# A change to a kernel

A Trainium2 kernel in raw Bass. Each change is traced through the code before it is run; then its result is given, and at the end why.

## The inputs

The reference program's inputs, by name, type and shape:

~~~text
x: float32 [8, 128, 256]
ctx_2048: float32 [8, 128, 256]
L0_attn_norm_w: float32 [256]
L0_attn_wq: float32 [2048, 256]
L0_attn_wk: float32 [2048, 256]
L0_attn_wv: float32 [2048, 256]
L0_attn_wo: float32 [256, 2048]
L0_attn_qA: float32 [16, 256]
L0_attn_qB: float32 [2048, 16]
L0_attn_kA: float32 [16, 256]
L0_attn_kB: float32 [2048, 16]
L0_attn_vA: float32 [16, 256]
L0_attn_vB: float32 [2048, 16]
L0_attn_oA: float32 [16, 2048]
L0_attn_oB: float32 [256, 16]
L0_xattn_time_decay: float32 [256]
L0_xattn_time_first: float32 [256]
L0_ffn_gate_cp: float32 [2033]
L0_ffn_up_cp: float32 [2033]
L0_ffn_down_cp: float32 [2033]
~~~

## The kernel

This version passes the check below. Parts that the changes do not touch are left out, as marked.

~~~python
from contextlib import ExitStack
import concourse.bass as bass
from concourse import mybir
F32 = mybir.dt.float32
F32R = mybir.dt.float32r
BF16 = mybir.dt.bfloat16
I32 = mybir.dt.int32
ALU = mybir.AluOpType
ACT = mybir.ActivationFunctionType
AX = mybir.AxisListType
P = 128
B, T, D = 8, 128, 256
H, DH = 16, 128
RANK = 16
WINDOW = 64
INTER = 1024
PAIRS = H // 2
GROUPS = 2
GB = B // GROUPS
GT = GB * T
DC = D // P
UNITS = PAIRS * GROUPS * 2
IB = INTER // P
CHUNK = 256
COLUMNS = D * INTER // P
RMS_EPS = 1e-6
LN_EPS = 1e-5
LORA_SCALE = 1.0 / RANK
NO_STATE = -1e38
FORGET = -2e38
MASKED = -3e38
RING = 4
BLK_Q0, BLK_K0, BLK_LV = 0, 1, 2
BLK_Q1, BLK_K1, BLK_V0 = 3, 4, 5
BLK_Q2, BLK_K2, BLK_LWO, BLK_GEN = 7, 8, 9, 10
BLK_LQK0, BLK_Q3, BLK_K3, BLK_V1, BLK_LQK1 = 13, 14, 15, 16, 18
PAIR_BLOCKS = 19
FIRST_BLOCKS = 4
BLK_Q = [BLK_Q0, BLK_Q1, BLK_Q2, BLK_Q3]
BLK_K = [BLK_K0, BLK_K1, BLK_K2, BLK_K3]
MID = {BLK_Q0: 0, BLK_K0: 1, BLK_Q1: 2, BLK_K1: 3, BLK_Q2: 4, BLK_K2: 5, BLK_GEN: 6, BLK_GEN + 1: 7,
       BLK_GEN + 2: 8, BLK_Q3: 9, BLK_K3: 10}
PAIR_MIDS = 11
CHUNKS = GROUPS * DC
FIRST_MIDS = 2
def block_at(p, k):
    if isinstance(p, int) and p == PAIRS - 1 and k > BLK_LQK0:
        k -= 1
    return FIRST_BLOCKS + PAIR_BLOCKS * p + k
def mid_at(p, k):
    return FIRST_MIDS + PAIR_MIDS * p + MID[k]
def bank_user_before(p, k):
    if k >= RING:
        return block_at(p, k - RING)
    if isinstance(p, int) and p == 0:
        return [2, 0, 1, 3][k]
    return block_at(p - 1, {0: BLK_V1, 1: BLK_V1 + 1, 2: BLK_LQK1, 3: BLK_K3}[k])
def wait_for(engine, sem, count):
    if isinstance(count, int) and count <= 0:
        return
    engine.wait_ge(sem, count)
def decoder_layer(nc, x, ctx_t, small, consts, lora_a, lora_b, w_qkv, w_o, knots, spline, piece, out):
    with ExitStack() as stack:
        def sb(name, shape, dt=F32):
            return stack.enter_context(nc.sbuf_tensor(name, shape, dt))
        def ps(name):
            return stack.enter_context(nc.psum_tensor(name, [P, 512], F32))
        def sem(name):
            return stack.enter_context(nc.semaphore(name))
# ... lines 70 to 82 left out
        lb = sb("lb", [96, 3 * D], F32R)
        w_raw = sb("w_raw", [P, 3, 512])
        wo_raw = sb("wo_raw", [P, 512])
        w_sum = sb("w_sum", [P, 2, 512])
# ... lines 87 to 128 left out
        la_raw = scan_bufs[0:96, 0:2, :].rearrange("p a n -> p (a n)")[:, 0:4 * D].rearrange("p (k n) -> p k n", k=4)
        raw_part = [w_raw[:, n, :].rearrange("p (b t) -> p b t", b=GB) for n in range(3)]
        out_gap, e_old, e_new = [q_t[0], raw_part[0]], [q_t[1], raw_part[1]], [k_t[0], raw_part[2]]
        state_gap = [v_now[1][:, 2 * n:2 * n + 2, :].rearrange("p a n -> p (a n)").rearrange("p (b t) -> p b t", b=GB)
# ... lines 133 to 146 left out
        got_ident, got_cst = sem("got_ident"), sem("got_cst")
        got_lb, got_w, got_wo = sem("got_lb"), sem("got_w"), sem("got_wo")
        got_knots, got_tab, got_second, got_v = sem("got_knots"), sem("got_tab"), sem("got_second"), sem("got_v")
        stored = sem("stored")
# ... lines 151 to 165 left out
        ot_full, ot_hi_ready, ot_ready = sem("ot_full"), sem("ot_hi_ready"), sem("ot_ready")
        wo_full, acc_added = sem("wo_full"), sem("acc_added")
        stats_step, stats_ready, ln_step, ln_inv_ready, ln_ready = (
            sem("stats_step"), sem("stats_ready"), sem("ln_step"), sem("ln_inv_ready"), sem("ln_ready"))
# ... lines 170 to 187 left out
        def weight_views(w, p, part):
            if w < 2:
                dst = fw[w][part][:, bass.ds(CHUNK * p, CHUNK)].rearrange("p (h i) -> p h i", h=DC)
                return dst, made[:, w, :].rearrange("p (i h) -> p h i", h=DC)
            per = CHUNK // IB
            dst = fw[w][part][:, :].rearrange("p (i h) -> p i h", i=IB)[:, :, bass.ds(per * p, per)]
            return dst, made[:, w, :].rearrange("p (h i) -> p i h", i=IB)
        block = stack.enter_context(nc.Block())
        @block.sync
        def _(sp):
            def three_times(dst, src):
                for n in range(3):
                    ins = sp.dma_start(dst[32 * n:32 * n + 32], src)
                    yield ins
            def load_lora_b(e):
                for ins in three_times(lb_raw, lora_b[bass.ds(e, 1), :, :].rearrange("a r n -> (a r) n")):
                    ins.then_inc(got_lb, 16)
            def load_w(p):
                sp.dma_start(w_raw[:, :, :].rearrange("p k n -> p (k n)"),
                             w_qkv[bass.ds(p, 1), :, :].rearrange("a p n -> (a p) n")).then_inc(got_w, 16)
            def load_wo(p):
                sp.dma_start(wo_raw[:, :], w_o[bass.ds(p, 1), :, :].rearrange("a p n -> (a p) n")
                             ).then_inc(got_wo, 16)
            def load_spline(p):
                sp.dma_start(knot_rows[:, :], knots[bass.ds(p, 1), :, :].rearrange("a p n -> (a p) n")
                             ).then_inc(got_knots, 16)
                for n in range(3):
                    sp.dma_start(spline_tab[32 * n:32 * n + 32, :, :].rearrange("p k n -> p (k n)"),
                                 spline[bass.ds(p, 1), :, :].rearrange("a p n -> (a p) n")).then_inc(got_tab, 16)
            def load_piece(p):
                sp.dma_start(second[:, :], piece[bass.ds(p, 1), :, :].rearrange("a p n -> (a p) n")
                             ).then_inc(got_second, 16)
# ... lines 220 to 234 left out
            with sp.Fori(0, PAIRS - 1) as i:
                sp.wait_ge(blk_free, block_at(i, BLK_LV) + 1)
                load_w(i + 1)
                sp.wait_ge(coef_made, i + 1)
                load_spline(i + 1)
                sp.wait_ge(lb_ready, i + 2)
                load_lora_b(i + 2)
                sp.wait_ge(blk_free, block_at(i, BLK_LWO) + 1)
                load_wo(i + 1)
                sp.wait_ge(blk_free, block_at(i, BLK_GEN + 2) + 1)
                load_piece(i + 1)
            out_view = out.rearrange("b t d -> t b d")
# ... lines 247 to 250 left out
        @block.tensor
        def _(pe):
            def product(dst, lhs, rhs, first, last):
                (lh, ll), (rh, rl) = lhs, rhs
                pe.matmul(dst, lh, rh, start=first, stop=False, skip_group_check=True)
                pe.matmul(dst, lh, rl, start=False, stop=False, skip_group_check=True)
                return pe.matmul(dst, ll, rh, start=False, stop=last, skip_group_check=True)
            def bank_for(p, k):
                wait_for(pe, blk_free, bank_user_before(p, k) + 1)
                return ring[k % RING]
            def lora_qk(p, hh, k):
                bank = bank_for(p, k)
                for m in range(2):
                    for dc in range(DC):
                        n = 2 * m + dc
                        mm = pe.matmul(bank[:, P * n:P * n + P], la[:, m, P * dc:P * dc + P],
                                       lb[:, P * hh:P * hh + P], start=True, stop=True)
                mm.then_inc(blk_full, 1)
            def lora_v(p):
                bank = bank_for(p, BLK_LV)
                for dc in range(DC):
                    mm = pe.matmul(bank[:, 256 * dc:256 * dc + 256], la[:, 2, P * dc:P * dc + P],
                                   lb[:, 256:512], start=True, stop=True)
                mm.then_inc(blk_full, 1)
            def lora_o(p):
                wait_for(pe, lb_ready, p + 2)
                bank = bank_for(p, BLK_LWO)
                for hh in range(2):
                    mm = pe.matmul(bank[:, 256 * hh:256 * hh + 256], lb[:, 512 + P * hh:512 + P * hh + P],
                                   la[:, 3, :], start=True, stop=True)
                mm.then_inc(blk_full, 1)
            def project(p, c, m):
                g, hh = c // 2, c % 2
                wait_for(pe, w_ready, 4 * p + 1 + hh)
                bank = bank_for(p, (BLK_Q, BLK_K)[m][c])
                cols = slice(GT * g, GT * g + GT)
                for dc in range(DC):
                    w = [wqk[hh][part][:, 2 * m + dc, :] for part in range(2)]
                    mm = product(bank[:, :], w, (xt_hi[:, dc, cols], xt_lo[:, dc, cols]), dc == 0, dc == DC - 1)
                mm.then_inc(blk_full, 1)
            def values(p, g):
                wait_for(pe, w_ready, 4 * p + 3)
                for j in range(2):
                    bank = bank_for(p, (BLK_V0, BLK_V1)[g] + j)
                    for n in range(2):
                        b = GB * g + 2 * j + n
                        for dc in range(DC):
                            xs = [t[:, dc, T * b:T * b + T] for t in (xt_hi, xt_lo)]
                            mm = product(bank[:, 256 * n:256 * n + 256], xs, [wv[part][:, dc, :] for part in range(2)],
                                         dc == 0, dc == DC - 1)
                    mm.then_inc(blk_full, 1)
            def spline_weights(p, w):
                wait_for(pe, coef_ready, p + 1)
                bank = bank_for(p, BLK_GEN + w)
                pe.matmul(bank[:, :], phi[0:96, w, :], coef_hi[:, :, :].rearrange("p a n -> p (a n)"),
                          start=True, stop=False)
                pe.matmul(bank[:, :], phi[0:96, w, :], coef_lo[:, :, :].rearrange("p a n -> p (a n)"),
                          start=False, stop=True).then_inc(blk_full, 1)
            def scores(u, par):
                wait_for(pe, q_ready, u + 1)
                wait_for(pe, k_ready, u + 1)
                wait_for(pe, masked, u)
                for b in range(GB):
                    mm = pe.matmul(s_bank[:, T * b:T * b + T], q_t[par][:, b, :], k_t[par][:, b, :],
                                   start=True, stop=True)
                mm.then_inc(scores_ready, 1)
            def turn_probs(u, par):
                wait_for(pe, prob_ready, u + 1)
                wait_for(pe, ot_ready, u)
                for b in range(GB):
                    mm = pe.transpose(to_bank[:, T * b:T * b + T], prob[par][:, b, :], ident)
                mm.then_inc(pt_full, 1)
            def probs_v(u, p, c):
                g, hh = c // 2, c % 2
                wait_for(pe, pt_ready, u + 1)
                wait_for(pe, blk_free, block_at(p, (BLK_V0, BLK_V1)[g] + 1) + 1)
                for b in range(GB):
                    mm = pe.matmul(to_bank[:, T * b:T * b + T], v_now[g][:, b, DH * hh:DH * hh + DH], pt[:, b, :],
                                   start=True, stop=True)
                mm.then_inc(ot_full, 1)
            def out_project(u, p, c):
                g, hh = c // 2, c % 2
                wait_for(pe, ot_ready, u + 1)
                if hh == 0:
                    wait_for(pe, w_ready, 4 * p + 4)
                    wait_for(pe, acc_added, 1 + 4 * p + 2 * g)
                for b in range(GB):
                    o = (ot_hi[:, b, :], ot_lo[:, b, :])
                    mm = product(wo_bank[b // 2][:, 256 * (b % 2):256 * (b % 2) + 256], o,
                                 [wo[part][:, hh, :] for part in range(2)], hh == 0 and b % 2 == 0, hh == 1)
                mm.then_inc(wo_full, 1)
            def slot(s, p, c):
                static = isinstance(s, int)
                active = not static or s < UNITS
                if active:
                    project(p, c, 0)
                    project(p, c, 1)
                if not static or 0 <= s - 1 < UNITS:
                    scores(s - 1, (c + 1) % 2)
                if not static or 0 <= s - 2 < UNITS:
                    turn_probs(s - 2, c % 2)
                if not static or 0 <= s - 3 < UNITS:
                    out_project(s - 3, p - (c < 3), (c + 1) % 4)
                if active:
                    if c == 0:
                        lora_v(p)
                    if c == 1:
                        values(p, 0)
                    if c == 2:
                        lora_o(p)
                        spline_weights(p, 0)
                        spline_weights(p, 1)
                    if c == 3:
                        values(p, 1)
                        if not static or p + 1 < PAIRS:
                            lora_qk(p, 1, BLK_LQK1)
                if not static or 0 <= s - 2 < UNITS:
                    probs_v(s - 2, p - (c < 2), (c + 2) % 4)
                if active and c == 2:
                    spline_weights(p, 2)
                    if not static or p + 1 < PAIRS:
                        lora_qk(p, 0, BLK_LQK0)
            pe.wait_ge(la_ready, 1)
            pe.wait_ge(lb_ready, 1)
            for hh in range(2):
                for m in range(2):
                    for dc in range(DC):
                        n = 2 * m + dc
                        mm = pe.matmul(ring[1 + hh][:, P * n:P * n + P], la[:, m, P * dc:P * dc + P],
                                       lb[:, P * hh:P * hh + P], start=True, stop=True)
                mm.then_inc(blk_full, 1)
            def x_to_features(g, banks, full):
                for dc in range(DC):
                    for j in range(GB):
                        b = GB * g + j
                        wait_for(pe, x_normed, b + 1)
                        mm = pe.transpose(banks[dc][:, T * j:T * j + T], acc[:, b, P * dc:P * dc + P], ident)
                    mm.then_inc(full, 1)
            pe.wait_ge(got_ident, 16)
            x_to_features(0, (ring[0], ring[3]), blk_full)
            pe.wait_ge(blk_free, 4)
            slot(0, 0, 0)
            x_to_features(1, wo_bank, xt1_full)
            pe.wait_ge(phi_cast, 1)
            slot(1, 0, 1)
            pe.wait_ge(xt1_ready, DC)
            slot(2, 0, 2)
            slot(3, 0, 3)
            with pe.Fori(1, PAIRS - 1) as pair:
                for c in range(4):
                    slot(4 * pair + c, pair, c)
            for s in range(UNITS - 4, UNITS + 2):
                slot(s, s // 4, s % 4)
            def x1_to_channels(g):
                wait_for(pe, ln_ready, GB * (g + 1))
                wait_for(pe, blk_free, block_at(PAIRS - 1, BLK_V1 + 1) + 1)
                for c in range(DC):
                    for j in range(GB):
                        mm = pe.transpose(x1_bank[g][c][:, T * j:T * j + T],
                                          x_raw[:, GB * g + j, P * c:P * c + P], ident)
                    mm.then_inc(x1t_full, 1)
            def y_to_tokens(g):
                wait_for(pe, y_ready, DC * (g + 1))
                if g == 0:
                    wait_for(pe, masked, UNITS)
                    wait_for(pe, ot_ready, UNITS)
                for j, bank in enumerate((s_bank, to_bank)):
                    for n in range(2):
                        b = 2 * j + n
                        for c in range(DC):
                            mm = pe.transpose(bank[:, 256 * n + P * c:256 * n + P * c + P], y_t[c][:, b, :], ident)
                    mm.then_inc(y_full, 1)
            def x2_to_features(g):
                wait_for(pe, ln_ready, GB * (2 + g + 1))
                for c, bank in enumerate((s_bank, to_bank)):
                    for j in range(GB):
                        mm = pe.transpose(bank[:, T * j:T * j + T], x_raw[:, GB * g + j, P * c:P * c + P], ident)
                    mm.then_inc(x2t_full, 1)
            def down(g, ib):
                n = IB * g + ib
                wait_for(pe, inner_ready, n + 1)
                if ib == 0:
                    wait_for(pe, acc_added if g == 0 else down_added, 1 + 4 * PAIRS if g == 0 else 2 * g)
                for b in range(GB):
                    a = [part[:, b, :] for part in inner_parts[n % 2]]
                    mm = product(wo_bank[b // 2][:, 256 * (b % 2):256 * (b % 2) + 256], a,
                                 [fw[2][part][:, 256 * ib:256 * ib + 256] for part in range(2)],
                                 ib == 0 and b % 2 == 0, ib == IB - 1)
                mm.then_inc(down_full, 1)
            def ffn(g, after_up, after_down):
# ... lines 441 to 461 left out
            x1_to_channels(0)
            slot(UNITS + 2, PAIRS, 2)
            y_to_tokens(0)
            x1_to_channels(1)
# ... lines 466 to 470 left out
        def _(act):
            copy = nc.scalar.activation
            def halves(p, c, m):
                k = (BLK_Q, BLK_K)[m][c]
                s = 4 * p + c
                wait_for(act, blk_full, block_at(p, k) + 1)
                wait_for(act, (q_ready, k_ready)[m], s)
                bank = ring[k % RING]
                flat = turned[m][:, :, :].rearrange("p b t -> p (b t)")
                copy(flat[0:64, :], bank[64:128, :], ACT.Copy)
                copy(flat[64:128, :], bank[0:64, :], ACT.Copy).then_inc(blk_mid, 1)
            def high_weights(n_parity, dst, free):
                wait_for(act, blk_free, free)
                copy(dst, w_sum[:, n_parity, :], ACT.Copy).then_inc(w_hi_ready, 1)
            def lora_high(e):
                wait_for(act, got_lb, 48 * (e + 1))
                copy(lb[:, :], lb_raw[:, :], ACT.Copy).then_inc(lb_hi_ready, 1)
            def flat3(t):
                return t.rearrange("p a b -> p (a b)")
            def exponentials(u, par):
                wait_for(act, max_ready, u + 1)
                wait_for(act, inv_ready, u)
                for b in range(GB):
                    ins = copy(prob[par][:, b, :], prob[par][:, b, :], ACT.Exp,
                               bias=neg_max[:, b:b + 1], scale=1.0, accum_out=row_sum[:, b:b + 1])
                ins.then_inc(exp_ready, 1)
            def first_piece(p, w):
                k = BLK_GEN + w
                wait_for(act, blk_full, block_at(p, k) + 1)
                wait_for(act, fw_ready, 3 * p - 2 + w)
                copy(made[:, w, :], ring[k % RING][:, 0:CHUNK], ACT.Copy).then_inc(blk_mid, 1)
            def high_spline(p, w):
                wait_for(act, blk_free, block_at(p, BLK_GEN + w) + 1)
                dst, src = weight_views(w, p, 0)
                copy(dst, src, ACT.Copy).then_inc(fw_hi_ready, 1)
            def high_out(u):
                wait_for(act, ot_full, u + 1)
                wait_for(act, wo_full, u)
                copy(flat3(ot_hi[:, :, :]), to_bank[:, :], ACT.Copy).then_inc(ot_hi_ready, 1)
            def slot(s, p, c):
                static = isinstance(s, int)
                active = not static or s < UNITS
                if active:
                    halves(p, c, 0)
                    halves(p, c, 1)
                if not static or 0 <= s - 2 < UNITS:
                    wait_for(act, pt_full, s - 1)
                    wait_for(act, ot_full, s - 2)
                    copy(flat3(pt[:, :, :]), to_bank[:, :], ACT.Copy).then_inc(pt_ready, 1)
                if not static or 0 <= s - 1 < UNITS:
                    exponentials(s - 1, (c + 1) % 2)
                if active and c == 0:
                    wait_for(act, blk_full, block_at(p, BLK_LV) + 1)
                    high_weights(0, flat3(wv[0][:, :, :]), block_at(p, BLK_LV) + 1)
                if active and c == 1:
                    wait_for(act, blk_full, block_at(p, BLK_LV) + 1)
                    lora_high(p + 1)
                    wait_for(act, coef_made, p + 1)
                    if not static or p > 0:
                        wait_for(act, blk_full, block_at(p, BLK_GEN + 2) + 1 - PAIR_BLOCKS)
                    copy(flat3(coef_hi[:, :, :]), flat3(coef[:, :, :]), ACT.Copy).then_inc(coef_hi_ready, 1)
                if active and c == 2:
                    first_piece(p, 0)
                    first_piece(p, 1)
                    wait_for(act, blk_full, block_at(p, BLK_LWO) + 1)
                    wait_for(act, wo_full, 4 * p)
                    high_weights(1, flat3(wo[0][:, :, :]), block_at(p, BLK_LWO) + 1)
                    first_piece(p, 2)
                if not static or 0 <= s - 2 < UNITS:
                    high_out(s - 2)
                if c == 3 and (not static or p + 1 < PAIRS):
                    wait_for(act, blk_full, block_at(p, BLK_LQK1) + 1)
                    high_weights(1, flat3(wqk[1][0][:, :, :]), block_at(p, BLK_LQK1) + 1)
                if active and c == 2:
                    for w in range(3):
                        high_spline(p, w)
                    if not static or p + 1 < PAIRS:
                        wait_for(act, blk_full, block_at(p, BLK_LQK0) + 1)
                        high_weights(0, flat3(wqk[0][0][:, :, :]), block_at(p, BLK_LQK0) + 1)
            act.dma_start(cst[:, 0:2, :], consts[:, 0:2, :]).then_inc(got_ident, 16)
            act.dma_start(sm[:, :, :], small).then_inc(got_small, 16)
# ... lines 552 to 555 left out
            def sum_squares(g):
                wait_for(act, (got_x0, got_x1)[g], 16)
                for b in range(GB * g, GB * g + GB):
                    if b:
                        act.wait_ge(squared, b)
                    copy(squares[:, :], x_raw[:, b, :], ACT.Square, accum_out=sum_sq[:, b:b + 1]).then_inc(squared, 1)
            def x_high(g, banks, full, full_before, ready):
                act.wait_ge(got_small, 16)
                for dc in range(DC):
                    act.wait_ge(full, full_before + dc + 1)
                    copy(xt_hi[:, dc, GT * g:GT * g + GT], banks[dc][:, :], ACT.Copy, scale=sm[:, 0, dc:dc + 1]
                         ).then_inc(ready, 1)
# ... lines 568 to 575 left out
            copy(decay[:, :], sm[:, 1, :], ACT.Exp).then_inc(decay_exp, 1)
            slot(0, 0, 0)
            x_high(1, wo_bank, xt1_full, 0, xt1_hi_ready)
            for s in range(1, 4):
                slot(s, 0, s)
            with act.Fori(1, PAIRS - 1) as pair:
                for c in range(4):
                    slot(4 * pair + c, pair, c)
            for s in range(UNITS - 4, UNITS + 2):
                slot(s, s // 4, s % 4)
            def copy_k(n):
                g, c = n // DC, n % DC
                wait_for(act, x1t_full, n + 1)
                wait_for(act, exts_set, 5)
                wait_for(act, out_gap_ready, n - 1)
                wait_for(act, state_gap_ready, n - 1)
                copy(k_ext[n % 2][:, :, 1:], x1_bank[g][c][:, :].rearrange("p (b t) -> p b t", b=GB), ACT.Copy
                     ).then_inc(k_copied, 1)
            def exponential(n, buf, argument, ready, scale=1.0):
                wait_for(act, argument, n + 1)
                copy(buf, buf, ACT.Exp, scale=scale).then_inc(ready, 1)
            def exp_keep(n):
                exponential(n, keep[:, :, 1:], keep_arg, keep_ready)
            def exp_add_k(n):
                wait_for(act, state_gap_ready, n + 1)
                wait_for(act, add_v_ready, n)
                wait_for(act, bb_ready, n)
                copy(add_k[:, :, 1:], state_gap[n % 2], ACT.Relu).then_inc(add_k_arg, 1)
                exponential(n, add_k[:, :, 1:], add_k_arg, add_k_ready, scale=-1.0)
            def exp_old(n):
                wait_for(act, out_gap_ready, n + 1)
                wait_for(act, den_old_ready, n - 1)
                wait_for(act, num_old_ready, n - 1)
                copy(e_old[n % 2][:, :, :], out_gap[n % 2][:, :, :], ACT.Relu).then_inc(e_old_arg, 1)
                exponential(n, e_old[n % 2][:, :, :], e_old_arg, e_old_ready, scale=-1.0)
            def exp_new(n):
                exponential(n, e_new[n % 2][:, :, :], e_new_arg, e_new_ready)
            def x2_high(g):
                for c, bank in enumerate((s_bank, to_bank)):
                    wait_for(act, x2t_full, DC * g + c + 1)
                    copy(xt_hi[:, c, GT * g:GT * g + GT], bank[:, :], ACT.Copy).then_inc(x2t_hi, 1)
            def ffn(g, between):
                def high(n):
                    wait_for(act, up_used, n + 1)
                    wait_for(act, down_full, n - 1)
                    copy(flat3(inner_parts[n % 2][0][:, :, :]), flat3(gated[n % 2][:, :, :]), ACT.Copy
                         ).then_inc(inner_hi_ready, 1)
                for ib in range(IB):
                    n = IB * g + ib
                    wait_for(act, gate_full, n + 1)
                    wait_for(act, gate_used, n - 1)
                    copy(flat3(th[n % 2]), ring[2 * (n % 2)][:, :], ACT.Tanh, scale=0.5).then_inc(tanh_ready, 1)
                    if ib:
                        high(n - 1)
                    for step, chunk in between[ib]:
                        step(chunk)
                high(IB * g + IB - 1)
            copy_k(0)
            copy_k(1)
            for n in range(DC):
                for step in (exp_keep, exp_add_k, exp_old, exp_new):
                    step(n)
            copy_k(2)
            copy_k(3)
            x2_high(0)
            ffn(0, [[(exp_keep, 2), (exp_add_k, 2), (exp_old, 2), (exp_new, 2)], [],
                    [(exp_keep, 3), (exp_add_k, 3)], [(exp_old, 3), (exp_new, 3)], [], [], [], []])
            x2_high(1)
            ffn(1, [[]] * IB)
        @block.vector
        def _(dve):
            v = nc.vector
            def flat3(t):
                return t.rearrange("p a b -> p (a b)")
            def flat(t):
                return flat3(t[:, :, :])
            def low(dst, src, high):
                return v.tensor_tensor(dst, src, high.bitcast(F32), ALU.subtract)
            def cosine(p, c, m):
                k = (BLK_Q, BLK_K)[m][c]
                wait_for(dve, blk_mid, mid_at(p, k) + 1)
                wait_for(dve, (q_ready, k_ready)[m], 4 * p + c)
                v.tensor_tensor(straight[m][:, :, :], ring[k % RING][:, :].rearrange("p (b t) -> p b t", b=GB),
                                rope_cos[m].unsqueeze(1).to_broadcast([P, GB, T]), ALU.mult).then_inc(blk_free, 1)
            def sum_weights(n, parity, k, blk, raw, got, count):
                wait_for(dve, blk_full, blk + 1)
                wait_for(dve, got, count)
                wait_for(dve, w_ready, n - 1)
                v.scalar_tensor_tensor(w_sum[:, parity, :], ring[k % RING][:, :], LORA_SCALE, raw, ALU.mult, ALU.add
                                       ).then_inc(blk_free, 1)
            def lora_low(e):
                wait_for(dve, lb_hi_ready, e + 1)
                low(lb[32:64, :], lb_raw[32:64, :], lb[32:64, :]).then_inc(lb_ready, 1)
            def add_rotated(u, p, c, m, ready):
                dst = (q_t, k_t)[m][c % 2]
                wait_for(dve, turned_ready, 2 * u + m + 1)
                wait_for(dve, blk_free, block_at(p, (BLK_Q, BLK_K)[m][c]) + 1)
                wait_for(dve, scores_ready, u - 1)
                v.tensor_tensor(dst[:, :, :], straight[m][:, :, :], turned[m][:, :, :], ALU.add).then_inc(ready, 1)
            def add_to_acc(u, p, g):
                wait_for(dve, wo_full, u + 1)
                wait_for(dve, acc_added, 1 + 4 * p)
                for j in range(2):
                    part = acc[:, GB * g + 2 * j:GB * g + 2 * j + 2, :]
                    v.tensor_tensor(flat3(part), wo_bank[j][:, :], flat3(part), ALU.add).then_inc(acc_added, 1)
            def new_values(p, g, j):
                k = (BLK_V0, BLK_V1)[g] + j
                wait_for(dve, blk_full, block_at(p, k) + 1)
                v.tensor_copy(flat3(v_now[g][:, 2 * j:2 * j + 2, :]), ring[k % RING][:, :]).then_inc(blk_free, 1)
            def second_piece(p, w):
                k = BLK_GEN + w
                wait_for(dve, blk_mid, mid_at(p, k) + 1)
                wait_for(dve, got_second, 16 * (p + 1))
                dve.sem_inc(piece_due, 1)
                v.copy_predicated(made[:, w, :], second[:, :], ring[k % RING][:, CHUNK:2 * CHUNK]
                                  ).then_inc(blk_free, 1)
            def low_spline(p, w):
                wait_for(dve, fw_hi_ready, 3 * p + w + 1)
                dst, src = weight_views(w, p, 1)
                low(dst, src, weight_views(w, p, 0)[0]).then_inc(fw_ready, 1)
            def slot(s, p, c):
                static = isinstance(s, int)
                active = not static or s < UNITS
                if active and c == 3 and (not static or s >= 4):
                    add_to_acc(s - 4, p - 1, c // 2)
                if active:
                    cosine(p, c, 0)
                if not static or 0 <= s - 1 < UNITS:
                    par = (c + 1) % 2
                    wait_for(dve, scores_ready, s)
                    wait_for(dve, pt_full, s - 2)
                    v.tensor_tensor(prob[par][:, :, :], s_bank[:, :].rearrange("p (b t) -> p b t", b=GB),
                                    cst[:, 1, :].unsqueeze(1).to_broadcast([P, GB, T]), ALU.add).then_inc(masked, 1)
                    wait_for(dve, masked, s)
                    wait_for(dve, exp_ready, s - 1)
                    v.tensor_reduce(neg_max[:, :], prob[par][:, :, :], AX.X, ALU.max, negate=True
                                    ).then_inc(max_ready, 1)
                if active:
                    cosine(p, c, 1)
                    add_rotated(s, p, c, 0, q_ready)
                    add_rotated(s, p, c, 1, k_ready)
                if static and s >= UNITS and c == 2:
                    add_to_acc(s - 3, p - 1, 1)
                if not static or 0 <= s - 1 < UNITS:
                    wait_for(dve, exp_ready, s)
                    wait_for(dve, prob_ready, s - 1)
                    v.reciprocal(row_inv[:, :], row_sum[:, :]).then_inc(inv_ready, 1)
                if active:
                    if c == 0:
                        sum_weights(4 * p + 2, 0, BLK_LV, block_at(p, BLK_LV), w_raw[:, 2, :], got_w, 16 * (p + 1))
                    if c in (1, 3):
                        new_values(p, c // 2, 0)
                        new_values(p, c // 2, 1)
                    if c == 2:
                        sum_weights(4 * p + 3, 1, BLK_LWO, block_at(p, BLK_LWO), wo_raw[:, :], got_wo, 16 * (p + 1))
                    if c == 1:
                        lora_low(p + 1)
                    if c == 2:
                        for w in range(3):
                            second_piece(p, w)
                    if c == 3 and (not static or p + 1 < PAIRS):
                        sum_weights(4 * p + 5, 1, BLK_LQK1, block_at(p, BLK_LQK1), w_raw[:, 1, :], got_w, 16 * (p + 2))
                if c == 0 and (not static or s >= 4):
                    add_to_acc(s - 3, p - 1, 0)
                if static and s == UNITS:
                    dve.wait_ge(acc_added, 1 + 4 * (PAIRS - 1) + 2)
                    norm_stats(0, 0, acc)
                if not static or 0 <= s - 2 < UNITS:
                    wait_for(dve, ot_hi_ready, s - 1)
                    low(flat(ot_lo), to_bank[:, :], flat(ot_hi)).then_inc(ot_ready, 1)
                if active and c == 2:
                    if not static or p + 1 < PAIRS:
                        sum_weights(4 * p + 4, 0, BLK_LQK0, block_at(p, BLK_LQK0), w_raw[:, 0, :], got_w,
                                    16 * (p + 2))
                    for w in range(3):
                        low_spline(p, w)
            def norm_stats(n, g, src):
                half_at = n % 2
                wait_for(dve, ln_ready, GB * (n - 1))
                for j in range(GB):
                    v.bn_stats(stats[:, half_at, j, :], src[:, GB * g + j, :]).then_inc(stats_step, 1)
                for j in range(GB):
                    wait_for(dve, stats_step, GB * n + j + 1)
                    v.bn_aggr(mean_var[:, half_at, j, :], stats[:, half_at, j, :]).then_inc(stats_ready, 1)
            def norm_apply(n, g, src):
                half_at = n % 2
                wait_for(dve, ln_inv_ready, n + 1)
                wait_for(dve, stats_ready, GB * n + GB)
                for j in range(GB):
                    b = GB * g + j
                    v.tensor_scalar(x_raw[:, b, :], src[:, b, :], mean_var[:, half_at, j, 0:1],
                                    ln_inv[:, half_at, j:j + 1], ALU.subtract, ALU.mult).then_inc(ln_ready, 1)
            def x_over_rms(g):
                wait_for(dve, rms_ready, g + 1)
                for b in range(GB * g, GB * g + GB):
                    v.tensor_scalar(acc[:, b, :], x_raw[:, b, :], rms_inv[:, b:b + 1], None, ALU.mult
                                    ).then_inc(x_normed, 1)
            def x_low(g, banks, high_ready, ready):
                dve.wait_ge(got_small, 16)
                for dc in range(DC):
                    cols = slice(GT * g, GT * g + GT)
                    dve.wait_ge(high_ready, dc + 1)
                    v.scalar_tensor_tensor(xt_lo[:, dc, cols], banks[dc][:, :], sm[:, 0, dc:dc + 1],
                                           xt_hi[:, dc, cols].bitcast(F32), ALU.mult, ALU.subtract).then_inc(ready, 1)
            lora_low(0)
            dve.wait_ge(got_ident, 16)
            sum_weights(0, 0, 1, 0, w_raw[:, 0, :], got_w, 16)
            sum_weights(1, 1, 2, 1, w_raw[:, 1, :], got_w, 16)
            x_over_rms(0)
            x_low(0, (ring[0], ring[3]), blk_mid, blk_free)
            x_over_rms(1)
            dve.wait_ge(got_cst, 16)
            slot(0, 0, 0)
            x_low(1, wo_bank, xt1_hi_ready, xt1_ready)
            slot(1, 0, 1)
            dve.wait_ge(xt1_full, DC)
            v.tensor_scalar(acc[:, :, :], x_raw[:, :, :], 2.0, None, ALU.mult).then_inc(acc_added, 1)
            slot(2, 0, 2)
            slot(3, 0, 3)
            with dve.Fori(1, PAIRS - 1) as pair:
                for c in range(4):
                    slot(4 * pair + c, pair, c)
            dve.wait_ge(decay_exp, 1)
            v.tensor_scalar(decay[:, :], decay[:, :], -1.0, None, ALU.mult).then_inc(tables_step, 1)
            for c in range(DC):
                v.memset(decay_tab[c][:, :, :], 0.0).then_inc(tables_step, 1)
            dve.wait_ge(tables_step, 1 + DC)
            for c in range(DC):
                v.tensor_scalar(decay_tab[c][:, :, :], decay_tab[c][:, :, :], decay[:, c:c + 1], None, ALU.add
                                ).then_inc(tables_step, 1)
            dve.wait_ge(tables_step, 1 + 2 * DC)
            for c in range(DC):
                v.memset(decay_tab[c][:, :, 0:1], FORGET).then_inc(tables_step, 1)
            v.memset(k_first[:, :, 0:1], NO_STATE).then_inc(exts_set, 1)
            for t in (keep, add_k, add_v):
                v.memset(t[:, :, 0:1], 0.0).then_inc(exts_set, 1)
            for s in range(UNITS - 4, UNITS + 1):
                slot(s, s // 4, s % 4)
            def scan_top(n):
                wait_for(dve, k_copied, n + 1)
                wait_for(dve, out_gap_ready, n - 1)
                wait_for(dve, state_gap_ready, n - 1)
                v.tensor_tensor_scan(flat(top[n % 2]), flat(decay_tab[n % DC]), flat(k_ext[n % 2]), NO_STATE,
                                     ALU.add, ALU.max).then_inc(top_ready, 1)
            def make_state_gap(n):
                c = n % DC
                wait_for(dve, top_ready, n + 1)
                wait_for(dve, keep_arg, n - 1)
                wait_for(dve, add_k_arg, n - 1)
                v.scalar_tensor_tensor(state_gap[n % 2], top[n % 2][:, :, 0:T], decay[:, c:c + 1],
                                       k_ext[n % 2][:, :, 1:], ALU.add, ALU.subtract).then_inc(state_gap_ready, 1)
            def make_out_gap(n):
                c = n % DC
                wait_for(dve, top_ready, n + 1)
                wait_for(dve, e_old_arg, n - 1)
                wait_for(dve, e_new_arg, n - 1)
                v.scalar_tensor_tensor(out_gap[n % 2][:, :, :], k_ext[n % 2][:, :, 1:], sm[:, 2, c:c + 1],
                                       top[n % 2][:, :, 0:T], ALU.add, ALU.subtract).then_inc(out_gap_ready, 1)
            def arg_keep(n):
                wait_for(dve, state_gap_ready, n + 1)
                wait_for(dve, aa_ready, n)
                wait_for(dve, bb_ready, n)
                v.tensor_scalar(keep[:, :, 1:], state_gap[n % 2], 0.0, None, ALU.min).then_inc(keep_arg, 1)
            def arg_new(n):
                wait_for(dve, out_gap_ready, n + 1)
                wait_for(dve, new_v_ready, n - 1)
                wait_for(dve, den_ready, n - 1)
                v.tensor_scalar(e_new[n % 2][:, :, :], out_gap[n % 2][:, :, :], 0.0, None, ALU.min
                                ).then_inc(e_new_arg, 1)
            def scan_bb(n):
                wait_for(dve, keep_ready, n + 1)
                wait_for(dve, add_k_ready, n + 1)
                wait_for(dve, den_old_ready, n)
                v.tensor_tensor_scan(flat(bb), flat(keep), flat(add_k), 0.0, ALU.mult, ALU.add).then_inc(bb_ready, 1)
            def scan_aa(n):
                wait_for(dve, keep_ready, n + 1)
                wait_for(dve, add_v_ready, n + 1)
                wait_for(dve, num_old_ready, n)
                v.tensor_tensor_scan(flat(aa), flat(keep), flat(add_v), 0.0, ALU.mult, ALU.add).then_inc(aa_ready, 1)
            def invert_den(n):
                wait_for(dve, den_ready, n + 1)
                wait_for(dve, y_ready, n)
                v.reciprocal(den_inv[:, :, :], den[:, :, :]).then_inc(den_inv_ready, 1)
            def add_den(n):
                wait_for(dve, den_old_ready, n + 1)
                wait_for(dve, e_new_ready, n + 1)
                v.tensor_tensor(den[:, :, :], den[:, :, :], e_new[n % 2][:, :, :], ALU.add).then_inc(den_ready, 1)
            def add_num(n):
                wait_for(dve, num_old_ready, n + 1)
                wait_for(dve, new_v_ready, n + 1)
                v.tensor_tensor(num[:, :, :], num[:, :, :], new_v[:, :, :], ALU.add).then_inc(num_ready, 1)
            def make_y(n):
                g, c = n // DC, n % DC
                wait_for(dve, num_ready, n + 1)
                wait_for(dve, den_inv_ready, n + 1)
                wait_for(dve, y_full, 2 * g)
                v.tensor_tensor(y_t[c][:, :, :], num[:, :, :], den_inv[:, :, :], ALU.mult).then_inc(y_ready, 1)
            def add_y(g):
                for j, bank in enumerate((s_bank, to_bank)):
                    part = flat3(x_raw[:, GB * g + 2 * j:GB * g + 2 * j + 2, :])
                    wait_for(dve, y_full, 2 * g + j + 1)
                    v.tensor_tensor(part, bank[:, :], part, ALU.add).then_inc(y_added, 1)
                dve.wait_ge(y_added, 2 * g + 2)
            def x2_low(g):
                for c, bank in enumerate((s_bank, to_bank)):
                    cols = slice(GT * g, GT * g + GT)
                    wait_for(dve, x2t_hi, DC * g + c + 1)
                    low(xt_lo[:, c, cols], bank[:, :], xt_hi[:, c, cols]).then_inc(x2t_ready, 1)
# ... lines 884 to 896 left out
            def second_stats(g):
                norm_stats(2 + g, g, x_raw)
            def second_apply(g):
                norm_apply(2 + g, g, x_raw)
            def add_down(g):
                wait_for(dve, down_full, IB * (g + 1))
                for j in range(2):
                    part = flat3(x_raw[:, GB * g + 2 * j:GB * g + 2 * j + 2, :])
                    v.scalar_tensor_tensor(part, wo_bank[j][:, :], 0.5, part, ALU.mult, ALU.add
                                           ).then_inc(down_added, 1)
                dve.wait_ge(down_added, 2 * g + 2)
            norm_apply(0, 0, acc)
            dve.wait_ge(w_ready, 4 * PAIRS)
            v.memset(k_second[:, :, 0:1], NO_STATE).then_inc(exts_set, 1)
            slot(UNITS + 1, PAIRS, 1)
            dve.wait_ge(tables_step, 1 + 3 * DC)
            dve.wait_ge(exts_set, 5)
            dve.wait_ge(got_v, 16)
            dve.wait_ge(ot_full, UNITS)
            dve.wait_ge(ln_ready, GB)
            scan_top(0)
# ... lines 918 to 921 left out
            scan_top(1)
            slot(UNITS + 2, PAIRS, 2)
            scan_bb(0)
            scan_aa(0)
# ... lines 926 to 937 left out
            make_y(1)
            dve.wait_ge(acc_added, 1 + 4 * PAIRS)
            norm_stats(1, 1, acc)
            add_y(0)
# ... lines 942 to 963 left out
        def _(pool):
            gp = nc.gpsimd
            def flat3(t):
                return t.rearrange("p a b -> p (a b)")
            def sine(p, c, m):
                s = 4 * p + c
                wait_for(pool, blk_mid, mid_at(p, (BLK_Q, BLK_K)[m][c]) + 1)
                gp.tensor_tensor(turned[m][:, :, :], turned[m][:, :, :],
                                 rope_sin[m].unsqueeze(1).to_broadcast([P, GB, T]), ALU.mult).then_inc(turned_ready, 1)
            def low_weights(n, parity, dst, high):
                wait_for(pool, w_hi_ready, n + 1)
                gp.tensor_tensor(dst, w_sum[:, parity, :], high.bitcast(F32), ALU.subtract).then_inc(w_ready, 1)
            def slot(s, p, c):
                static = isinstance(s, int)
                active = not static or s < UNITS
                if active and c == 0 and (not static or p > 0):
                    low_weights(4 * p + 1, 1, flat3(wqk[1][1][:, :, :]), flat3(wqk[1][0][:, :, :]))
                if c == 3 and (not static or p + 1 < PAIRS):
                    low_weights(4 * p + 4, 0, flat3(wqk[0][1][:, :, :]), flat3(wqk[0][0][:, :, :]))
                if active:
                    sine(p, c, 0)
                    sine(p, c, 1)
                if active and c == 1:
                    wait_for(pool, got_knots, 16 * (p + 1))
                    wait_for(pool, got_tab, 48 * (p + 1))
                    wait_for(pool, coef_ready, p)
                    gp.tensor_tensor(coef[:, :, :], spline_tab[:, :, :],
                                     knot_rows[:, :].unsqueeze(1).to_broadcast([96, 2, CHUNK]), ALU.mult
                                     ).then_inc(coef_made, 1)
                if not static or 0 <= s - 1 < UNITS:
                    par = (c + 1) % 2
                    wait_for(pool, inv_ready, s)
                    gp.tensor_tensor(prob[par][:, :, :], prob[par][:, :, :],
                                     row_inv[:, :].unsqueeze(2).to_broadcast([P, GB, T]), ALU.mult
                                     ).then_inc(prob_ready, 1)
                if active and c == 0:
                    low_weights(4 * p + 2, 0, flat3(wv[1][:, :, :]), flat3(wv[0][:, :, :]))
                if active and c == 1:
                    wait_for(pool, coef_hi_ready, p + 1)
                    gp.tensor_tensor(flat3(coef_lo[:, :, :]), flat3(coef[:, :, :]),
                                     flat3(coef_hi[:, :, :]).bitcast(F32), ALU.subtract).then_inc(coef_ready, 1)
                if active and c == 2:
                    low_weights(4 * p + 3, 1, flat3(wo[1][:, :, :]), flat3(wo[0][:, :, :]))
            gp.memset(half[:, :], -0.5).then_inc(half_set, 1)
            pool.wait_ge(half_set, 1)
            def rms_inverse(g):
                cols = slice(GB * g, GB * g + GB)
                pool.wait_ge(squared, GB * (g + 1))
                gp.tensor_scalar(mean_sq[:, cols], sum_sq[:, cols], 1.0 / D, RMS_EPS, ALU.mult, ALU.add
                                 ).then_inc(rms_step, 1)
                pool.wait_ge(rms_step, g + 1)
                gp.tensor_tensor(rms_inv[:, cols], mean_sq[:, cols], half[:, cols], ALU.pow).then_inc(rms_ready, 1)
# ... lines 1016 to 1024 left out
            for s in range(4):
                slot(s, 0, s)
            with pool.Fori(1, PAIRS - 1) as pair:
                for c in range(4):
                    slot(4 * pair + c, pair, c)
            for s in range(UNITS - 4, UNITS + 3):
                slot(s, s // 4, s % 4)
            def norm_inverse(n):
                half_at = n % 2
                wait_for(pool, stats_ready, GB * (n + 1))
                wait_for(pool, ln_ready, GB * (n - 1))
                gp.tensor_scalar(var_eps[:, half_at, :], mean_var[:, half_at, :, 1], LN_EPS, None, ALU.add
                                 ).then_inc(ln_step, 1)
                wait_for(pool, ln_step, n + 1)
                gp.tensor_tensor(ln_inv[:, half_at, :], var_eps[:, half_at, :], half[:, 0:GB], ALU.pow
                                 ).then_inc(ln_inv_ready, 1)
            def v_part(n):
                g, c = n // DC, n % DC
                return v_t[:, c, GT * g:GT * g + GT].rearrange("p (b t) -> p b t", b=GB)
            def make_add_v(n):
                wait_for(pool, add_k_ready, n + 1)
                wait_for(pool, aa_ready, n)
                gp.tensor_tensor(add_v[:, :, 1:], add_k[:, :, 1:], v_part(n), ALU.mult).then_inc(add_v_ready, 1)
            def old_den(n):
                wait_for(pool, bb_ready, n + 1)
                wait_for(pool, e_old_ready, n + 1)
                wait_for(pool, den_inv_ready, n)
                gp.tensor_tensor(den[:, :, :], e_old[n % 2][:, :, :], bb[:, :, 0:T], ALU.mult
                                 ).then_inc(den_old_ready, 1)
            def old_num(n):
                wait_for(pool, aa_ready, n + 1)
                wait_for(pool, e_old_ready, n + 1)
                wait_for(pool, y_ready, n)
                gp.tensor_tensor(num[:, :, :], e_old[n % 2][:, :, :], aa[:, :, 0:T], ALU.mult
                                 ).then_inc(num_old_ready, 1)
            def make_new_v(n):
                wait_for(pool, e_new_ready, n + 1)
                wait_for(pool, num_ready, n)
                gp.tensor_tensor(new_v[:, :, :], e_new[n % 2][:, :, :], v_part(n), ALU.mult).then_inc(new_v_ready, 1)
            def add_den(n):
                wait_for(pool, den_old_ready, n + 1)
                wait_for(pool, e_new_ready, n + 1)
                gp.tensor_tensor(den[:, :, :], den[:, :, :], e_new[n % 2][:, :, :], ALU.add).then_inc(den_ready, 1)
            def add_num(n):
                wait_for(pool, num_old_ready, n + 1)
                wait_for(pool, new_v_ready, n + 1)
                gp.tensor_tensor(num[:, :, :], num[:, :, :], new_v[:, :, :], ALU.add).then_inc(num_ready, 1)
            def make_y(n):
                g, c = n // DC, n % DC
                wait_for(pool, num_ready, n + 1)
                wait_for(pool, den_inv_ready, n + 1)
                wait_for(pool, y_full, 2 * g)
                gp.tensor_tensor(y_t[c][:, :, :], num[:, :, :], den_inv[:, :, :], ALU.mult).then_inc(y_ready, 1)
            def ffn(g, between):
                for ib in range(IB):
                    n = IB * g + ib
                    for step, chunk in between[ib]:
                        step(chunk)
                    wait_for(pool, inner_hi_ready, n + 1)
                    hi, lo = inner_parts[n % 2]
                    gp.tensor_tensor(lo[:, :, :], gated[n % 2][:, :, :], hi[:, :, :].bitcast(F32), ALU.subtract
                                     ).then_inc(inner_ready, 1)
# ... lines 1087 to 1106 left out
def spline_tables():
    import numpy as np
    knots_n = max(16, int(INTER * D / 128.9))
    t = np.linspace(0.0, knots_n - 1.0, D * INTER, dtype=np.float64)
    interval = np.clip(np.floor(t).astype(np.int64), 0, knots_n - 2).reshape(COLUMNS, P)
# ... lines 1112 to 1195 left out
def kernel(**inputs):
# ... lines 1197 to 1202 left out
    for name, a in lay_out(inputs).items():
        a = _np.ascontiguousarray(a)
        arrays[f"in_{name}_dram"] = a
        args.append(nc.dram_tensor(f"in_{name}_dram", a.shape, _mybir.dt.from_np(a.dtype), kind="ExternalInput").ap())
    args.append(nc.dram_tensor("out_0_dram", (B, T, D), F32, kind="ExternalOutput").ap())
# ... lines 1208 to 1211 left out
~~~

## The check

Each version is built for the chip and then run in the instruction-level simulator with its race detector on. The run must end, and the outputs must be finite and agree with the reference within bounds. A version can fail by a data race, a semaphore race, a deadlock, NaN or inf, wrong values, a read of memory that it has not written, or a refusal by the build. The simulator fills memory that was never written with NaN and refuses most reads of bytes that still belong to an earlier tile.

## Change 1, to the kernel above

~~~diff
--- before.py
+++ after.py
@@ -696,8 +696,6 @@
             def slot(s, p, c):
                 static = isinstance(s, int)
                 active = not static or s < UNITS
-                if active and c == 3 and (not static or s >= 4):
-                    add_to_acc(s - 4, p - 1, c // 2)
                 if active:
                     cosine(p, c, 0)
                 if not static or 0 <= s - 1 < UNITS:
@@ -714,8 +712,6 @@
                     cosine(p, c, 1)
                     add_rotated(s, p, c, 0, q_ready)
                     add_rotated(s, p, c, 1, k_ready)
-                if static and s >= UNITS and c == 2:
-                    add_to_acc(s - 3, p - 1, 1)
                 if not static or 0 <= s - 1 < UNITS:
                     wait_for(dve, exp_ready, s)
                     wait_for(dve, prob_ready, s - 1)
@@ -743,10 +739,11 @@
                 if not static or 0 <= s - 2 < UNITS:
                     wait_for(dve, ot_hi_ready, s - 1)
                     low(flat(ot_lo), to_bank[:, :], flat(ot_hi)).then_inc(ot_ready, 1)
+                if active and c == 2 and (not static or p + 1 < PAIRS):
+                    sum_weights(4 * p + 4, 0, BLK_LQK0, block_at(p, BLK_LQK0), w_raw[:, 0, :], got_w, 16 * (p + 2))
+                if c == 2 and (not static or s >= 4):
+                    add_to_acc(s - 3, p - 1, 1)
                 if active and c == 2:
-                    if not static or p + 1 < PAIRS:
-                        sum_weights(4 * p + 4, 0, BLK_LQK0, block_at(p, BLK_LQK0), w_raw[:, 0, :], got_w,
-                                    16 * (p + 2))
                     for w in range(3):
                         low_spline(p, w)
             def norm_stats(n, g, src):
@@ -788,10 +785,10 @@
             slot(0, 0, 0)
             x_low(1, wo_bank, xt1_hi_ready, xt1_ready)
             slot(1, 0, 1)
+            slot(2, 0, 2)
+            slot(3, 0, 3)
             dve.wait_ge(xt1_full, DC)
             v.tensor_scalar(acc[:, :, :], x_raw[:, :, :], 2.0, None, ALU.mult).then_inc(acc_added, 1)
-            slot(2, 0, 2)
-            slot(3, 0, 3)
             with dve.Fori(1, PAIRS - 1) as pair:
                 for c in range(4):
                     slot(4 * pair + c, pair, c)
~~~

### Trace

1. Hunks, all in the VectorE block.
- Hunk 1 removes `add_to_acc(s - 4, p - 1, 1)` from the start of `c == 3` slots. It touches `acc`, `wo_bank`, `wo_full`, `acc_added`.
- Hunk 2 removes the early tail call `add_to_acc(s - 3, p - 1, 1)` for `s >= UNITS`, `c == 2`.
- Hunk 3 keeps `sum_weights(4 * p + 4, ...)` in place and adds `add_to_acc(s - 3, p - 1, 1)` after it for every `c == 2`, `s >= 4`, before `low_spline`.
- Hunk 4 moves `acc = 2 * x_raw` with its `acc_added` increment from before `slot(2, 0, 2)` to after `slot(3, 0, 3)`.

2. Hunks 1 and 3, arguments. Old call at s=4p+3: u=4p-1, pair p-1, g=1. New call at s=4p+2: u=4p-1, pair p-1, g=1. Identical. Calls occur at s=6, 10, ..., 30 and at s=34 through `slot(UNITS + 2, PAIRS, 2)`: eight calls, as before. The g=0 calls stay at s=4, 8, ..., 32. The order is still g0(0) at s=4, g1(0) at s=6, g0(1) at s=8, so `acc_added` counts 1, 3, 5, 7, ... up to 33 = `1 + 4 * PAIRS`.

3. Can the new wait `wo_full >= 4p` be met in VectorE slot 4p+2? The increment comes from `out_project(4p - 1, p - 1, 3)` in PE slot 4p+2. It has hh=1, so it waits only on `ot_ready >= 4p`, given by `low(flat(ot_lo), ...)` in VectorE slot 4p+1. VectorE has already waited on `blk_full` of `BLK_LQK0`, which PE issues later in that same slot. No cycle for p=1, p=4 or p=7 (at p=7 the `BLK_LWO` wait does the same).

4. Is `wo_bank` protected? The next PE write is `out_project(4p, p, 0)` in slot 4p+3, waiting `acc_added >= 1 + 4p`. For p=1 that is 5: init 1, g0(0) gives 3, g1(0) gives 5. The read of `wo_bank` follows `wo_full >= 4p`. Both sides are ordered by semaphores. The same-engine dependence on `acc` is covered by `wait_for(dve, acc_added, 1 + 4 * p)`, unchanged.

5. Hunk 2, tail. At s=34 `active` is false, s-1=33 and s-2=32 are outside `UNITS`=32, so the slot holds only `add_to_acc(31, 7, 1)`. Its place in the stream is unchanged; `dve.wait_ge(acc_added, 1 + 4 * PAIRS)` still reaches 33.

6. Hunk 4, data order on `acc`. PE reads `acc` in `x_to_features`; `dve.wait_ge(xt1_full, DC)` moves along with the write. The next `acc` access, `add_to_acc(1, 0, 0)` at s=4, waits `acc_added >= 1`. No race arises here.

7. Hunk 4, who waits for the first `acc_added` increment? PE slot 3 has s-3=0 and calls `out_project(0, p - (c < 3), (c + 1) % 4)` = `out_project(0, 0, 0)`: g=0, hh=0. It runs `wait_for(pe, acc_added, 1 + 4 * p + 2 * g)` with count 1, which is above 0, so the wait is emitted. PE stops there until `acc_added` is 1.

8. What does VectorE run before that increment now? All of `slot(3, 0, 3)`. No `add_to_acc` runs before it: the `c == 0` and `c == 2` calls need `s >= 4`. So `acc_added` is 0 through slot 3. In that slot, `c in (1, 3)` calls `new_values(0, 1, 0)`, with k=`BLK_V1`=16 and `wait_for(dve, blk_full, block_at(0, 16) + 1)` = 4+16+1 = 21.

9. When does `blk_full` reach 21? PE increments: prologue 2 (LoRA) + 2 (`x_to_features(0)`) = 4. Slot 0: Q0, K0, LV gives 7. Slot 1: Q1, K1, two value blocks gives 11. Slot 2: Q2, K2, LWO, three spline blocks, LQK0 gives 18. Slot 3: Q3, K3 gives 20. Increment 21 is the first bank of `values(0, 1)`, which stands after `out_project(0, 0, 0)` in PE's `slot`. With PE stopped at the `acc_added` wait, `blk_full` stays at 20.

10. The cycle. PE waits `acc_added >= 1` before `values(0, 1)`. VectorE waits `blk_full >= 21` in `new_values` before the `tensor_scalar` that increments `acc_added`. The printed increments of `acc_added` are all on VectorE. The old position, before `slot(2, 0, 2)`, supplied the 1 in time. The left-out lines hold declarations, loads, prologue steps and tail code; their contents are not assumed here.

11. Anything earlier? Slots 0 to 2 of pair 0 keep their instruction order: hunk 3 splits one `if` without reordering at s=2, and hunk 1 did nothing at s=3. The operands are those of existing instructions, so a build refusal has no new cause.

12. Weighing. Hunks 1 to 3 close on the counts of steps 2 to 5. Hunk 4 forms a wait cycle between PE and VectorE in slot 3 on every schedule, independent of timing, before any moved `add_to_acc` runs. The forecast is a deadlock.

Verdict before the run: it deadlocks (chance of passing: 2 in 100).

### Result

The version deadlocked.

~~~text
DeadlockException: Deadlock detected!
simulate(): machine quiescent with 32 timeline(s) still parked — deadlock:
  core 0 I-1704: parked on SemWait { wait: SyncWait { sync_type: semaphore, id: 149, ant_name: Some("ot_full"), wait_mode: sem_ge_imm, wait_value: Some(2), wait_reg: None }, receive_overhead_ns: 4 }
  core 0 I-2346: parked on SemWait { wait: SyncWait { sync_type: semaphore, id: 125, ant_name: Some("blk_full"), wait_mode: sem_ge_imm, wait_value: Some(21), wait_reg: None }, receive_overhead_ns: 7 }
  core 0 I-3259: parked on SemWait { wait: SyncWait { sync_type: semaphore, id: 130, ant_name: Some("w_hi_ready"), wait_mode: sem_ge_reg, wait_value: None, wait_reg: Some("Pool_tmp_3256") }, receive_overhead_ns: 35 }
  core 0 I-338: parked on SemWait { wait: SyncWait { sync_type: semaphore, id: 153, ant_name: Some("acc_added"), wait_mode: sem_ge_imm, wait_value: Some(1), wait_reg: None }, receive_overhead_ns: 29 }
[cut]
~~~

## Why change 1 failed

Another version passed the same check. Against the failing version:

~~~diff
--- before.py
+++ after.py
@@ -333,7 +333,8 @@
                 wait_for(pe, ot_ready, u + 1)
                 if hh == 0:
                     wait_for(pe, w_ready, 4 * p + 4)
-                    wait_for(pe, acc_added, 1 + 4 * p + 2 * g)
+                    if not (isinstance(u, int) and u == 0):
+                        wait_for(pe, acc_added, 1 + 4 * p + 2 * g)
                 for b in range(GB):
                     o = (ot_hi[:, b, :], ot_lo[:, b, :])
                     mm = product(wo_bank[b // 2][:, 256 * (b % 2):256 * (b % 2) + 256], o,
~~~

The rule comes from the code: each engine stops at a `wait_ge` until the count is met, and the change closes two such waits into a cycle.

PE slot 3 calls `out_project(0, 0, 0)`, which runs `wait_for(pe, acc_added, 1 + 4 * p + 2 * g)` = 1. The first increment, on `acc = 2 * x_raw`, now stands after VectorE's `slot(3, 0, 3)`. Inside that slot `new_values(0, 1, 0)` waits `blk_full >= 4 + 16 + 1` = 21. PE has given 4 + 3 + 4 + 7 + 2 = 20; the next comes from `values(0, 1)`, behind `out_project`. I-338 (`acc_added` 1) and I-2346 (`blk_full` 21) match. I-1704 is likely `high_out(1)`, and I-3259 likely Pool waiting behind ScalarE. In the original kernel the increment came before `slot(2, 0, 2)`.

The repair skips that wait for `u == 0`. This is a cure: the wait guards `wo_bank` against earlier readers, and at `u == 0` these are `x_high(1)` and `x_low(1)`, already covered by `pe.wait_ge(xt1_ready, DC)`; `x_low` follows `xt1_hi_ready`.

A chip would hang too (not run): the Trainium skill, "Debugging Trainium Hangs", names unsatisfiable semaphore waits as a cause of hangs.

The trace in hindsight. Steps 7 to 10 decided it: the count 1 on `acc_added`, the count 21 on `blk_full` and the tally of 20 all recount, and both waits appear in the message. Step 10 left open whether unprinted lines increment `acc_added`; the parked wait for 1 shows that none did in time. The passing version keeps all four hunks, which agrees in the simulator with steps 2 to 6. The trace named no second fault.

To carry over. When an instruction that increments a semaphore is moved later in its engine's stream, list every wait it now stands behind and check that none depends on an engine that is itself waiting for that increment. Evaluate waits such as `1 + 4 * p + 2 * g` at the first trip, where a setup instruction supplies the count.
